# A change to a kernel

A Trainium2 kernel in raw Bass. Each change is traced through the code before it is run; then its result is given, and at the end why.

## The kernel

This version passes the check below. Parts that the changes do not touch are left out, as marked.

~~~python
import itertools
import math
from contextlib import ExitStack
import numpy as np
import concourse.bass as bass
from concourse import mybir
ALU = mybir.AluOpType
ACT = mybir.ActivationFunctionType
AX = mybir.AxisListType
F32 = mybir.dt.float32
I32 = mybir.dt.int32
U32 = mybir.dt.uint32
BF16 = mybir.dt.bfloat16
QUBITS = 6
LAYERS = 3
ANGLES = LAYERS * QUBITS * 2
# ... lines 17 to 22 left out
CHUNK_BATCHES = (4, 4)
def build(nc, token_ids, angles, emb_two, emb_raw, qkv_w, gate_w, up_w, down_w, out):
    P = 128
    TOKENS = token_ids.shape[0] * token_ids.shape[1]
    BATCHES, SEQ = token_ids.shape
    D = qkv_w.shape[1] // 3
    D1 = D - P
    K1 = D1 + 1
    TILES = SEQ // P
    T = TOKENS // P
    E = gate_w.shape[1]
    HID = up_w.shape[1] // E
    HC = HID // P
    SCALE = 1.0 / math.sqrt(D)
    REGION = TOKENS + P
    STEP = 4
    BLOCKS = 2 * TOKENS // P + E - 1
    STEPS = -(-BLOCKS // STEP)
    ROWS = E * REGION + 2 * STEP * P
    HALF = BATCHES // 2
    ENDS = tuple(range(HALF, BATCHES + 1))
# ... lines 44 to 50 stand in the diff
    CHUNKS = len(CHUNK_BATCHES)
    LAST = [sum(CHUNK_BATCHES[:c + 1]) for c in range(CHUNKS)]
    TILE0 = [(LAST[c] - CHUNK_BATCHES[c]) * TILES for c in range(CHUNKS)]
    COUNT = [n * TILES for n in CHUNK_BATCHES]
    CT = max(COUNT)
# ... lines 56 to 60 left out
    FEATURE_BATCHES = (1, 3, 1, 3)
    FEATURE_LAST = [sum(FEATURE_BATCHES[:p + 1]) for p in range(len(FEATURE_BATCHES))]
    POWERS = CHUNK_BATCHES[0] - 1
    USED = ANGLES - QUBITS
    F = P // TILES
    PU = QUBITS + 1
    UNIT = 2 * QUBITS + 3
    GATE = UNIT + 1
    SHARE, DEST = UNIT + 1, UNIT + 2
# ... lines 70 to 75 stand in the diff
    ctx = ExitStack()
    with ctx:
        def sb(name, shape, dt=F32):
            return ctx.enter_context(nc.sbuf_tensor(name, shape, dt))
# ... lines 80 to 99 stand in the diff
        pair_b = table("pair_b", QUBITS - 2, 2, 3)
        pair_e = table("pair_e", QUBITS - 1, 9)
        pair_s = table("pair_s", QUBITS - 1, 2)
        pair_d = table("pair_d", QUBITS - 1, 3)
# ... lines 104 to 114 left out
        ev = sb("ev", [P, T, F])
        u = sb("u", [P, T, F])
        ident = sb("ident", [P, P])
        ones = sb("ones", [P, P])
        before_f = sb("before_f", [P, P])
        before = sb("before", [P, P], BF16)
        ones_b = sb("ones_b", [P, P], BF16)
# ... lines 122 to 125 left out
        gelu_ahead = sb("gelu_ahead", [P, 1])
# ... lines 127 to 140 left out
        m2 = sb("m2", [P, D])
        m2_sum = sb("m2_sum", [P, 1])
        m2_mean = sb("m2_mean", [P, 1])
        m2c = sb("m2c", [P, D + 1])
        mt0 = sb("mt0", [P, P])
# ... lines 146 to 152 stand in the diff
        form_w = sb("form_w", [P, 2, E, E])
        form_p = sb("form_p", [P, CT, 2, E, PU])
        form_s = sb("form_s", [P, CT, 2, E])
# ... lines 156 to 165 stand in the diff
        w_rep = sb("w_rep", [P, 2, TILES, TILES, F])
        var1_p = sb("var1_p", [P, CT, PU])
        var1_s = sb("var1_s", [P, CT])
        ve1 = sb("ve1", [P, CT])
# ... lines 170 to 178 left out
        at = sb("at", [P, P])
        t2 = sb("t2", [P, TILES, GATE + E])
# ... lines 181 to 195 left out
        both = sb("both", [P, BATCHES + 1, TILES + 1, E], BF16)
# ... lines 197 to 201 left out
        a2t = sb("a2t", [P, P])
        hres = sb("hres", [P, BATCHES, TILES * D])
        count_i = sb("count_i", [P, RUNS, E], I32)
# ... lines 205 to 207 left out
        bound = sb("bound", [P, 1 + RUNS * E])
        base = sb("base", [P, RUNS, E])
        skip = sb("skip", [P, 2, RUNS * E - 1])
        past = sb("past", [P, RUNS * E - 1])
# ... lines 212 to 222 stand in the diff
                    "p (k x) -> p k x", k=2)]
        bank_a = ctx.enter_context(nc.psum_tensor("bank_a", [P, TILES, 512], F32))
        bank_b = ctx.enter_context(nc.psum_tensor("bank_b", [P, 2, 512], F32))
        bank_c = ctx.enter_context(nc.psum_tensor("bank_c", [P, 512], F32))
        bank_d = ctx.enter_context(nc.psum_tensor("bank_d", [P, 512], F32))
# ... lines 228 to 265 left out
        up_copied = sem("up_copied")
# ... lines 267 to 276 left out
        max_done = sem("max_done")
        w_rep_done = sem("w_rep_done")
        queries_done = sem("queries_done")
        queries_copied = sem("queries_copied")
        st_done = sem("st_done")
        exp_done = sem("exp_done")
# ... lines 283 to 286 left out
        at_done = sem("at_done")
        at_copied = sem("at_copied")
        t2_done = sem("t2_done")
        t2_copied = sem("t2_copied")
# ... lines 291 to 297 left out
        gates_done = sem("gates_done")
        a2t_done = sem("a2t_done")
        a2t_copied = sem("a2t_copied")
        h2_done = sem("h2_done")
        h2_copied = sem("h2_copied")
        slot_done = sem("slot_done")
# ... lines 304 to 311 stand in the diff
        hid_done = sem("hid_done")
        gelu_done = sem("gelu_done")
        y_mm = sem("y_mm")
        y_done = sem("y_done")
        added = [sem(f"added{n}") for n in range(RESULTS)]
        landed = sem("landed")
        up_ready = sem("up_ready")
        sums_in = [sem(f"sums_in{n}") for n in range(SUMS)]
        sum_done = sem("sum_done")
# ... lines 321 to 326 stand in the diff
                    return min(2 * end * SEQ // P + E - 1, BLOCKS)
        def part_of(b):
            return [b < n for n in FEATURE_LAST].index(True)
        def part_tiles(p):
            c = [FEATURE_LAST[p] <= n for n in LAST].index(True)
            first = (FEATURE_LAST[p] - FEATURE_BATCHES[p]) * TILES
# ... lines 333 to 335 left out
        def of(entry, n):
            tensor, dims = entry
# ... lines 338 to 340 left out
        def angle(table, c, layer, gate):
            first = (2 * layer + gate) * QUBITS
# ... lines 343 to 351 left out
        def _(sp):
            sp.dma_start(ids[:, :, :], ids_view).then_inc(ids_in, 16)
            sp.dma_start(lift[:, :, :], emb_two).then_inc(small_in, 16)
            sp.dma_start(wqkv0[:, :], qkv_w[0:P, :]).then_inc(small_in, 16)
            sp.dma_start(wqkv1[:, :], qkv_w[P:D + 1, :]).then_inc(small_in, 16)
            sp.dma_start(raw[:, :], emb_raw).then_inc(small_in, 16)
            sp.dma_start(wg0[:, :], gate_w[0:P, :]).then_inc(small_in, 16)
            sp.dma_start(wg1[:, :], gate_w[P:D, :]).then_inc(small_in, 16)
            sp.dma_start(up0[:, :, :], up_w[0:P, :].rearrange("p (e h) -> p e h", e=E)).then_inc(up_in, 16)
            sp.dma_start(up1[0:K1, :, :], up_w[P:D + 1, :].rearrange("p (e h) -> p e h", e=E)).then_inc(up_in, 16)
            sp.wait_ge(ev_done, 1)
            sp.wait_ge(pads_ready, 2)
            for e in range(E):
                sp.dma_start(routed[e * REGION:(e + 1) * REGION, :].rearrange("(p n) f -> p n f", p=P),
                             pad_rows[:, :, :]).then_inc(pads_out, 16)
# ... lines 367 to 374 stand in the diff
                    sp.wait_ge(sum_done, b - SUMS + 1)
                sp.dma_start(expert_sums[b % SUMS], shares_view[b]).then_inc(sums_in[b % SUMS], 16)
# ... lines 377 to 386 stand in the diff
            sp.wait_ge(exp_done, 2 * BATCHES)
            sp.wait_ge(context_done, BATCHES)
            for b in range(BATCHES):
                sp.wait_ge(landed, blocks_until(b))
# ... lines 391 to 394 left out
            sp.wait_ge(h2_out, 16 * BATCHES)
        @block.gpsimd
        def _(pool):
            steps = [0]
            def step(instruction):
                steps[0] += 1
                instruction.then_inc(pool_step, 1)
            def join():
                pool.wait_ge(pool_step, steps[0])
# ... lines 404 to 406 left out
            pool.affine_select(out=ident[:, :], in_=ident[:, :], compare_op=ALU.not_equal, fill=1.0, base=0,
                               pattern=[[-1, P]], channel_multiplier=1).then_inc(ident_done, 1)
# ... lines 409 to 638 left out
        def _(dve):
            steps = [0]
            def step(instruction):
                steps[0] += 1
                instruction.then_inc(dve_step, 1)
            def join():
                dve.wait_ge(dve_step, steps[0])
# ... lines 646 to 891 left out
            def chain_ends(c):
                n = COUNT[c]
                c2, s2 = cos_of(c, 1, 0), sin_of(c, 1, 0)
                z, end, m = of(z_exp, n), of(ends, n), of(z_tmp, n)
                closed = of(chain, n)
                last = closed[:, 4]
# ... lines 898 to 926 left out
            step(dve.memset(ones_b[:, :], 1.0))
            step(dve.memset(own_row[:, :], 0.0))
            step(dve.memset(ends_of[:, 0, :], 0.0))
# ... lines 930 to 935 stand in the diff
            step(dve.tensor_scalar(own_row[:, 0:1], own[:, :], float(P), None, ALU.mult))
            step(dve.memset(both[:, 0, TILES, :], 0.0))
# ... lines 938 to 940 left out
            dve.memset(pad_rows[:, :, DEST:DEST + 1].bitcast(I32), 2 * TOKENS).then_inc(pads_ready, 2)
            dve.wait_ge(lifted_done, 1)
            dve.tensor_copy(lqk0[:, :, :], bank_a[:, 0:2, 0:P])
            dve.tensor_copy(lqk1[:, :, :], bank_a[0:D1, 0:2, P:2 * P]).then_inc(lifted_copied, 1)
# ... lines 945 to 965 left out
            def weights():
# ... lines 967 to 993 left out
            def features(p):
                c, first, last = part_tiles(p)
                n = last - first
                tiles = slice(first, last)
                own = slice(first - TILE0[c], last - TILE0[c])
# ... lines 999 to 1006 left out
            def row_max(b, h):
                dve.wait_ge(s_done, 2 * b + h + 1)
                dve.tensor_reduce(nmax[:, b % 2, 2 * h:2 * h + 2], bank_a[:, 0:2, :], AX.X, ALU.max, negate=True
                                  ).then_inc(max_done, 1)
            def spread_max(b):
                dve.wait_ge(max_done, 2 * b + 2)
# ... lines 1013 to 1016 left out
            def context(b):
                dve.wait_ge(pv_done, b + 1)
                pu = bank_c[:, 0:P].rearrange("p (j f) -> p j f", f=F)[:, :, 0:E]
                step(dve.reciprocal(rinv[:, :], pu[:, :, PU]))
                join()
                dve.tensor_tensor(ev[:, b * TILES:(b + 1) * TILES, PU:UNIT], pu,
                                  rinv[:, :].unsqueeze(2).to_broadcast([P, TILES, E]), ALU.mult).then_inc(pu_done, 1)
            def shares(b):
# ... lines 1025 to 1033 left out
                join()
                dve.tensor_tensor(ev[:, b * TILES:(b + 1) * TILES, GATE:GATE + E], shared[:, 0], shared[:, 1], ALU.add
                                  ).then_inc(gates_done, 1)
# ... lines 1037 to 1042 stand in the diff
                step(dve.tensor_reduce(slot_r[:, :, :], slot_e[:, :, :, :], AX.X, ALU.add))
                join()
# ... lines 1045 to 1052 stand in the diff
                                       ALU.mult))
                join()
                step(dve.tensor_reduce(var2_s[:, :], var2_p[:, :, :], AX.X, ALU.add))
# ... lines 1056 to 1219 left out
            row_max(6, 0)
            shares(3)
            context(4)
# ... lines 1223 to 1233 stand in the diff
                join()
                step(dve.tensor_copy(ends_of[:, 1:RUNS + 1, :], count_i[:, :, :]))
                step(dve.tensor_copy(cum[:, 0, 1:RUNS + 1, E // 2:], count_i[:, :, :]))
                join()
                pad = E // 2
                for n, shift in enumerate((1, 2, 4)):
                    step(dve.tensor_tensor(cum[:, 1 - n % 2, 1:RUNS + 1, pad:], cum[:, n % 2, 1:RUNS + 1, pad:],
                                           cum[:, n % 2, 1:RUNS + 1, pad - shift:pad + E - shift], ALU.add))
                    join()
                upto = cum[:, 1, :, pad:]
                step(dve.tensor_tensor(before_run[:, :, :], upto[:, 0:RUNS, E - 1:E].to_broadcast([P, RUNS, E]),
                                       upto[:, 0:RUNS, :], ALU.subtract))
                join()
                step(dve.tensor_tensor(bound[:, 1:].rearrange("p (r e) -> p r e", e=E), before_run[:, :, :],
                                       upto[:, 1:RUNS + 1, :], ALU.add))
                join()
                step(dve.tensor_tensor(base[:, :, :], ends_of[:, 0:RUNS, :],
                                       bound[:, 0:RUNS * E].rearrange("p (r e) -> p r e", e=E), ALU.subtract))
                step(dve.tensor_scalar(past[:, :], bound[:, 1:RUNS * E], own[:, 0:1], None, ALU.is_le))
                join()
                step(dve.scalar_tensor_tensor(base[:, :, :], base[:, :, :], float(P),
                                              exp_row[:, :].unsqueeze(1).to_broadcast([P, RUNS, E]), ALU.mult, ALU.add))
                join()
                flat = base[:, :, :].rearrange("p r e -> p (r e)")
                step(dve.tensor_tensor(skip[:, 0, :], flat[:, 1:RUNS * E], flat[:, 0:RUNS * E - 1], ALU.subtract))
                join()
                step(dve.tensor_tensor(passed_by[:, :, :], skip[:, :, :],
                                       past[:, :].unsqueeze(1).to_broadcast([P, 2, RUNS * E - 1]), ALU.mult))
# ... lines 1262 to 1268 stand in the diff
                context_and_root(i - 1)
                join()
                root_square()
# ... lines 1272 to 1282 stand in the diff
                half = TILES // 2 * D
                for k in range(2):
                    for x in (slice(0, half), slice(half, 2 * half)):
                        total = dve.tensor_tensor(hres[:, b, x], hres[:, b, x], expert_sums[b % SUMS][:, k, x], ALU.add)
                        if k == 0:
                            step(total)
                    if k == 0:
# ... lines 1290 to 1296 stand in the diff
                    first = dve.value_load(t_i[m:m + 1, 1:2], min_val=0, max_val=(E - 1) * WIDE)
# ... lines 1298 to 1304 stand in the diff
            for b in range(STEPS - ADDS_FROM, BATCHES):
                add_experts(b)
        @block.scalar
        def _(act):
            def trig(p):
                c, first, last = angle_tiles(p)
                own = slice(first - TILE0[c], last - TILE0[c])
# ... lines 1312 to 1315 left out
                act.activation(cosine[:, c % 2, :, own], folded[:, own, 0:USED].rearrange("p t f -> p f t"), ACT.Sin,
                               bias=half_pi[:, 0:1], scale=-1.0).then_inc(trig_done, 1)
            def up_copy(e):
                act.wait_ge(up_done, e + 1)
                act.copy(wide[:, e, HC * D:WIDE], bank_a[:, e % TILES, 0:HID]).then_inc(up_copied, 1)
            def keys_copy(b):
                act.wait_ge(keys_done, b + 1)
                act.copy(keys_t[:, b % 3, :], bank_d[:, :]).then_inc(keys_copied, 1)
            def wt_copy(b):
                act.wait_ge(wt_done, b + 1)
                act.copy(wt[:, b % 2, :], bank_a[:, 3, 0:P]).then_inc(wt_copied, 1)
            def queries_copy(b):
                act.wait_ge(queries_done, b + 1)
# ... lines 1329 to 1338 stand in the diff
                    act.wait_ge(context_done, b)
                act.activation(prob[:, 2 * h:2 * h + 2, :], bank_b[:, :, :], ACT.Exp).then_inc(exp_done, 1)
            def context_copy(b):
                act.wait_ge(context_done, b + 1)
# ... lines 1343 to 1350 stand in the diff
                    act.wait_ge(keys_done, b - 1)
                act.copy(u_rep[:, b % 2, :, :, 0:SHIFT + 1],
# ... lines 1353 to 1361 left out
            def gap_exponent(b):
                act.wait_ge(gap_done, b + 1)
                if b > 0:
                    act.wait_ge(gates_done, b)
                act.activation(gap_e[:, :], gap_2[:, :], ACT.Exp).then_inc(gap_exp, 1)
# ... lines 1367 to 1422 left out
            h2_copy(0, 1)
            wt_copy(6)
            keys_copy(6)
# ... lines 1426 to 1457 stand in the diff
                if m >= STEP:
                    act.wait_ge(y_mm, m - STEP + 1)
                act.activation(hid[:, n, :], bank_a[:, n, 0:HID], ACT.Gelu).then_inc(gelu_done, 1)
            def xt_copy(s):
# ... lines 1462 to 1464 left out
                act.copy(xt[:, 0, :], bank_d[:, 0:P]).then_inc(xt_copied, 1)
            def weighted(m):
                act.wait_ge(y_mm, m + 1)
# ... lines 1468 to 1478 stand in the diff
            for m in range(BLOCKS + 1):
# ... lines 1480 to 1489 stand in the diff
            pe.wait_ge(centered, 2)
            for i in range(2):
                pe.transpose(bank_b[:, i, 0:P], lift[:, i, 0:P], ident[:, :])
                mm = pe.transpose(bank_b[0:K1, i, P:2 * P], lift[:, i, P:D + 1], ident[:, :])
            mm.then_inc(lift_done, 1)
# ... lines 1495 to 1510 left out
            pe.transpose(bank_c[0:K1, P:2 * P], m2c[:, P:D + 1], ident[:, :]).then_inc(m2t_done, 1)
# ... lines 1512 to 1526 left out
            def flat(tensor, b):
                return tensor[:, b * TILES:(b + 1) * TILES, :].rearrange("p j f -> p (j f)")
# ... lines 1529 to 1547 left out
            def queries(b):
                pe.wait_ge(w_spread, b + 1)
                pe.wait_ge(w_rep_done, b + 1)
                if b + 1 in CHUNK_START:
                    pe.wait_ge(queries_copied, b)
                else:
                    pe.wait_ge(keys_copied, min(b + 2, BATCHES))
                for j in range(TILES):
                    mm = pe.transpose(bank_d[:, j * P:(j + 1) * P],
                                      w_rep[:, b % 2, j, :, :].rearrange("p g f -> p (g f)"), ident[:, :])
                mm.then_inc(queries_done, 1)
            def both_scores(bt, bs, h):
# ... lines 1560 to 1570 left out
                for n in range(2):
                    if 0 <= bt < BATCHES:
                        k = 2 * h + n
                        r = slice(k * F, (k + 1) * F)
                        mm = pe.matmul(bank_b[:, n, :], keys_t[r, bt % 3, k * P:(k + 1) * P], queries_t[r, :],
                                       start=True, stop=True)
                        if n == 1:
                            mm.then_inc(st_done, 1)
                    if 0 <= bs < BATCHES:
                        j = 2 * (1 - h) + n
                        r = slice(j * F, (j + 1) * F)
                        mm = pe.matmul(bank_a[:, n, :], wt[r, bs % 2, :], keys_t[r, bs % 3, :], start=True, stop=True)
                        if n == 1:
                            mm.then_inc(s_done, 1)
            def context(b):
                pe.wait_ge(exp_done, 2 * b + 2)
                if b > 0:
                    pe.wait_ge(pu_done, b)
                if b >= 2:
                    pe.wait_ge(rank_read, b if b in CHUNK_START else b - 1)
                for k in range(TILES):
                    for j in range(TILES):
                        mm = pe.matmul(bank_c[j * F:(j + 1) * F, 0:P], u[:, b * TILES + k, :],
                                       prob[:, k, j * P:(j + 1) * P], start=(k == 0), stop=(k == TILES - 1),
                                       skip_group_check=True)
                mm.then_inc(context_done, 1)
            def merged(b):
                pe.wait_ge(context_copied, b + 1)
                pe.transpose(bank_c[:, 0:P], context_t[:, :], ident[:, :]).then_inc(pv_done, 1)
            def a_transpose(b):
# ... lines 1601 to 1612 stand in the diff
                pe.wait_ge(mask_done, b + 1)
# ... lines 1614 to 1619 stand in the diff
                          both[:, b, TILES:TILES + 1, :].to_broadcast([P, TILES, E]), start=False, stop=False,
                          skip_group_check=True)
                for j in range(1, TILES):
                    mm = pe.matmul(bank_c[:, at_col + j * E:at_col + TILES * E], ones_b[:, :],
                                   both[:, b, 0:TILES - j, :].rearrange("p j e -> p (j e)"), start=False,
                                   stop=(j == TILES - 1), skip_group_check=True)
                mm.then_inc(rank_done, 1)
            def a2_transpose(b):
                pe.wait_ge(gates_done, b + 1)
                pe.wait_ge(wt_copied, min(b + 6, BATCHES))
                if b > 0:
                    pe.wait_ge(h2_copied, 2 * b)
                pe.transpose(bank_a[:, 3, 0:P], flat(ev, b), ident[:, :]).then_inc(a2t_done, 1)
            def residual(b, h):
                pe.wait_ge(a2t_copied, b + 1)
                pe.wait_ge(t2_copied, b + 4 if b + 4 in CHUNK_START else min(b + 3, BATCHES))
                pe.wait_ge(wt_copied, min(b + 6, BATCHES))
                if 2 * b + h > 0:
                    pe.wait_ge(h2_copied, 2 * b + h)
                for n in range(2):
# ... lines 1640 to 1651 stand in the diff
                    queries(i)
                if i >= 1:
                    context(i - 1)
# ... lines 1655 to 1696 left out
            residual(0, 1)
            factor(6)
            keys(6)
# ... lines 1700 to 1734 stand in the diff
                else:
# ... lines 1736 to 1775 stand in the diff
    from concourse.bass_utils import run_bass_kernel_spmd
    x = np.ascontiguousarray(x)
# ... lines 1778 to 1780 left out
    tiles = x.shape[1] // 128
    wide = 128 // tiles
# ... lines 1783 to 1808 left out
    for name in arrays:
        arrays[name] = np.ascontiguousarray(arrays[name])
        aps.append(nc.dram_tensor(name, arrays[name].shape, mybir.dt.from_np(arrays[name].dtype),
                                  kind="ExternalInput").ap())
# ... lines 1813 to 1816 left out
~~~

## The check

Each version is built for the chip and then run in the instruction-level simulator with its race detector on. The run must end, and the outputs must be finite and agree with the reference within bounds. A version can fail by a data race, a semaphore race, a deadlock, NaN or inf, wrong values, a read of memory that it has not written, or a refusal by the build. The simulator fills memory that was never written with NaN and refuses most reads of bytes that still belong to an earlier tile.

## Change 1, to the kernel above

~~~diff
--- before.py
+++ after.py
@@ -44,7 +44,10 @@
     RUNS = len(ENDS) + 1
     EARLY = (2 * HALF * SEQ - E * (P - 1)) // P // STEP * STEP
     SUMS = 3
-    RESULTS = 8
+    RESULTS = 24
+    EARLY_STEPS = EARLY // STEP
+    TAIL_FIRST = STEP
+    TAIL_PIECES = 3 * (BATCHES - HALF) - 1
     LAG = 4
     ADDS_FROM = (2 * HALF * SEQ // P + E) // STEP + 4
     WIDE = HC * D + HID
@@ -70,6 +73,7 @@
     SHIFT = QUBITS + 2
     routed = nc.dram_tensor("routed", (ROWS, F), F32, kind="Internal").ap()
     shares_out = nc.dram_tensor("shares_out", (2 * TOKENS, D), F32, kind="Internal").ap()
+    up_rows = nc.dram_tensor("up_rows", (E * F, HID), F32, kind="Internal").ap()
     shares_view = shares_out.rearrange("(k b p j) d -> b p k (j d)", k=2, b=BATCHES, j=TILES)
     ids_view = token_ids.rearrange("b (p j) -> p b j", j=TILES)
     out_view = out.rearrange("b (p j) d -> b p (j d)", j=TILES)
@@ -80,20 +84,28 @@
         def sem(name):
             return ctx.enter_context(nc.semaphore(name))
         ids = sb("ids", [P, BATCHES, TILES], I32)
-        theta_all = sb("theta_all", [P, T, ANGLES])
+        circuit = sb("circuit", [P, T * ANGLES + 4 * USED * CT + QUBITS * (8 + 16) * CT + 32 * CT])
+        circuit_room = [circuit[:, :], 0]
+        def behind(room, pattern, **sizes):
+            size = int(np.prod(list(sizes.values())))
+            room[1] += size
+            return room[0][:, room[1] - size:room[1]].rearrange(pattern, **sizes)
+        theta_all = behind(circuit_room, "p (t a) -> p t a", t=T, a=ANGLES)
         angle_stages = sb("angle_stages", [P, 3, CT, ANGLES])
         turns, turned, folded = [angle_stages[:, i] for i in range(3)]
-        sine = sb("sine", [P, 2, USED, CT])
-        cosine = sb("cosine", [P, 2, USED, CT])
+        sine = behind(circuit_room, "p (c a t) -> p c a t", c=2, a=USED, t=CT)
+        cosine = behind(circuit_room, "p (c a t) -> p c a t", c=2, a=USED, t=CT)
         half_pi = sb("half_pi", [P, 1])
         def table(name, *dims):
             return sb(name, [P, int(np.prod(dims)) * CT]), dims
-        bloch = table("bloch", QUBITS, 8)
+        def circuit_table(*dims):
+            return behind(circuit_room, "p (x) -> p x", x=int(np.prod(dims)) * CT), dims
+        bloch = circuit_table(QUBITS, 8)
         turn = table("turn", QUBITS, 3)
         turn_s = table("turn_s", QUBITS)
         step_m = table("step_m", QUBITS - 2, 8)
-        chain = table("chain", QUBITS, 16)
-        chain_q = table("chain_q", 4, 2, 2, 2)
+        chain = circuit_table(QUBITS, 16)
+        chain_q = circuit_table(4, 2, 2, 2)
         ends = table("ends", 6)
         tails = table("tails", 6)
         parity = table("parity", QUBITS - 1, 2)
@@ -146,7 +158,7 @@
         mt1 = sb("mt1", [K1, P])
         own_i = sb("own_i", [P, 1], I32)
         own = sb("own", [P, 1])
-        own_row = sb("own_row", [P, 2])
+        own_row = sb("own_row", [P, 3])
         exp_row = sb("exp_row", [P, E])
         var2_w = sb("var2_w", [P, TILES, GATE + E])
         form_d = sb("form_d", [F, 2, E, E])
@@ -156,10 +168,6 @@
         up_room = [up0[:, :, :].rearrange("p e h -> p (e h)"), 0]
         up_room_1 = [up1[:, :, :].rearrange("p e h -> p (e h)"), 0]
         angle_room = [angle_stages[:, :, :, :].rearrange("p a t f -> p (a t f)"), 0]
-        def behind(room, pattern, **sizes):
-            size = int(np.prod(list(sizes.values())))
-            room[1] += size
-            return room[0][:, room[1] - size:room[1]].rearrange(pattern, **sizes)
         wide = sb("wide", [P, E, WIDE])
         wide_flat = wide[:, :, :].rearrange("p e x -> p (e x)")
         u_rep = sb("u_rep", [P, 2, TILES, TILES, F])
@@ -212,11 +220,20 @@
         passed_by = sb("passed_by", [P, 2, RUNS * E - 1])
         t_sum = sb("t_sum", [P, 2])
         t_i = sb("t_i", [P, 2], I32)
+        early_i = sb("early_i", [P, E], I32)
+        early_cum = sb("early_cum", [P, 2, E // 2 + E])
+        early_skip = sb("early_skip", [P, 3, E - 1])
+        early_past = sb("early_past", [P, E - 1])
+        early_by = sb("early_by", [P, 3, E - 1])
+        early_sum = sb("early_sum", [P, 3])
+        t_early = sb("t_early", [P, 3], I32)
         xt = sb("xt", [P, 1, P])
         xb = behind(up_room, "p (m f) -> p m f", m=BLOCKS, f=F)
         up_now = behind(up_room, "p (r h) -> p r h", r=2, h=HID)
-        y = behind(up_room_1, "p (n d) -> p n d", n=RESULTS, d=D)
+        expert_room = [circuit[:, :], 0]
+        y = behind(expert_room, "p (n d) -> p n d", n=RESULTS, d=D)
         hid = behind(up_room_1, "p (n h) -> p n h", n=STEP, h=HID)
+        up_early = [behind(up_room_1 if s < 4 else expert_room, "p (h) -> p h", h=HID) for s in range(EARLY_STEPS)]
         expert_sums = [prob[:, :, :].rearrange("p j s -> p (j s)")[:, 0:2 * TILES * D].rearrange("p (k x) -> p k x", k=2),
                 behind(angle_room, "p (k x) -> p k x", k=2, x=TILES * D),
                 form_p[:, :, :, :, :].rearrange("p t i e f -> p (t i e f)")[:, 0:2 * TILES * D].rearrange(
@@ -304,8 +321,10 @@
         scattered_early = sem("scattered_early")
         scattered_late = sem("scattered_late")
         h2_out = sem("h2_out")
-        count_done = sem("count_done")
         table_done = sem("table_done")
+        early_done = sem("early_done")
+        up_out = sem("up_out")
+        early_up_in = [sem(f"early_up_in{s}") for s in range(EARLY_STEPS)]
         block_in = [sem(f"block_in{s}") for s in range(STEPS)]
         xt_done = sem("xt_done")
         xt_copied = sem("xt_copied")
@@ -321,6 +340,15 @@
         passed = sem("passed")
         def blocks_of(s):
             return range(s * STEP, min(s * STEP + STEP, BLOCKS))
+        def table_of(m):
+            return t_early if m < EARLY else t_i
+        def tail_piece(m):
+            k = 2 * ((m - TAIL_FIRST) // STEP) + m % STEP
+            return k + 1 if m >= TAIL_FIRST and m % STEP < 2 and k < TAIL_PIECES else None
+        def tail_issued(m):
+            done = [tail_piece(n) for n in range(m) if tail_piece(n) is not None]
+            turned = HALF + 1 + len([k for k in done if k % 3 == 0])
+            return turned, 2 * HALF + len(done) - (turned - HALF - 1)
         def blocks_until(b):
             for end in ENDS:
                 if b < end:
@@ -367,8 +395,15 @@
             sp.dma_start(routed[E * REGION:ROWS, :].rearrange("(p n) f -> p n f", p=P),
                          pad_rows[:, 0:2 * STEP, :]).then_inc(pads_out, 16)
             sp.dma_start(wide[:, :, 0:HC * D], down_w.rearrange("p (e x) -> p e x", e=E)).then_inc(down_in, 16)
+            sp.wait_ge(up_copied, E)
+            sp.dma_start(up_rows.rearrange("(e f) h -> f e h", f=F), wide[0:F, :, HC * D:WIDE]).then_inc(up_out, 16)
+            def load_up(m):
+                row = sp.value_load(t_early[m:m + 1, 2:3], min_val=0, max_val=(E - 1) * F)
+                n = m % STEP
+                sp.dma_start(up_early[m // STEP][n * F:(n + 1) * F, :], up_rows[bass.ds(row, F), :]
+                             ).then_inc(early_up_in[m // STEP], 16)
             def load_block(m):
-                row = sp.value_load(t_i[m:m + 1, 0:1], min_val=0, max_val=ROWS - P)
+                row = sp.value_load(table_of(m)[m:m + 1, 0:1], min_val=0, max_val=ROWS - P)
                 sp.dma_start(xb[:, m, :], routed[bass.ds(row, P), :]).then_inc(block_in[m // STEP], 16)
             def load_sums(b):
                 if b >= SUMS:
@@ -377,10 +412,15 @@
             def store(b):
                 sp.wait_ge(sum_done, b + 1)
                 sp.dma_start(out_view[b], hres[:, b, :]).then_inc(h2_out, 16)
+            sp.wait_ge(early_done, 1)
+            sp.wait_ge(up_out, 16)
+            sp.wait_ge(scattered_early, 16 * 2 * TILES * HALF)
+            for s in range(EARLY_STEPS):
+                for m in blocks_of(s):
+                    load_block(m)
+                for m in blocks_of(s):
+                    load_up(m)
             sp.wait_ge(table_done, 1)
-            sp.wait_ge(scattered_early, 16 * 2 * TILES * HALF)
-            for m in range(EARLY):
-                load_block(m)
             sp.wait_ge(scattered_late, 16 * 2 * TILES * (BATCHES - HALF))
             for m in range(EARLY, BLOCKS):
                 load_block(m)
@@ -930,6 +970,9 @@
             step(dve.memset(cum[:, :, :, :], 0.0))
             step(dve.memset(bound[:, 0:1], 0.0))
             step(dve.memset(skip[:, 1, :], float(WIDE)))
+            step(dve.memset(early_cum[:, :, :], 0.0))
+            step(dve.memset(early_skip[:, 1, :], float(WIDE)))
+            step(dve.memset(early_skip[:, 2, :], float(F)))
             step(dve.tensor_copy(own[:, :], own_i[:, :]))
             join()
             step(dve.memset(skip[:, 1, E - 1:RUNS * E - 1:E], float(-(E - 1) * WIDE)))
@@ -1037,6 +1080,9 @@
             def slots(b):
                 dve.wait_ge(rank_done, b + 1)
                 rank = bank_c[:, P:P + TILES * E].rearrange("p (j e) -> p j e", e=E)
+                if b == HALF - 1:
+                    step(dve.tensor_copy(early_i[:, :], bank_c[:, P + TILES * E:P + TILES * E + E]))
+                    join()
                 dve.tensor_tensor(slot_e[:, :, :, :], mask[:, b % 2],
                                   rank.unsqueeze(1).to_broadcast([P, 2, TILES, E]), ALU.mult).then_inc(rank_read, 1)
                 dve.wait_ge(rank_read, b + 1)
@@ -1045,8 +1091,9 @@
                 dve.scalar_tensor_tensor(slot[:, b], choice[:, b % 2], float(REGION), slot_r[:, :, :],
                                          ALU.mult, ALU.add).then_inc(slot_done, 1)
             def variance2(b):
+                gram_bank = bank_d[:, :] if b == BATCHES - 1 else bank_a[:, 2, :]
                 dve.wait_ge(t2_done, b + 1)
-                dve.tensor_copy(t2[:, :, :], bank_a[:, 2, 2 * P:2 * P + TILES * (GATE + E)].rearrange("p (j f) -> p j f", j=TILES)
+                dve.tensor_copy(t2[:, :, :], gram_bank[:, 2 * P:2 * P + TILES * (GATE + E)].rearrange("p (j f) -> p j f", j=TILES)
                                 ).then_inc(t2_copied, 1)
                 dve.wait_ge(t2_copied, b + 1)
                 step(dve.tensor_tensor(var2_p[:, :, :], t2[:, :, 0:GATE], ev[:, b * TILES:(b + 1) * TILES, 0:GATE],
@@ -1223,11 +1270,31 @@
             row_max(6, 1)
             spread_max(6)
             row_max(7, 0)
+            def early_table():
+                pad = E // 2
+                step(dve.tensor_scalar(early_i[:, :], early_i[:, :], 7, None, ALU.arith_shift_right))
+                join()
+                step(dve.tensor_copy(early_cum[:, 0, pad:], early_i[:, :]))
+                step(dve.tensor_scalar(early_skip[:, 0, :], early_i[:, 0:E - 1], float(-P), float(REGION), ALU.mult, ALU.add))
+                join()
+                for n, shift in enumerate((1, 2, 4)):
+                    step(dve.tensor_tensor(early_cum[:, 1 - n % 2, pad:], early_cum[:, n % 2, pad:],
+                                           early_cum[:, n % 2, pad - shift:pad + E - shift], ALU.add))
+                    join()
+                step(dve.tensor_scalar(early_past[:, :], early_cum[:, 1, pad:pad + E - 1], own[:, 0:1], None, ALU.is_le))
+                join()
+                step(dve.tensor_tensor(early_by[:, :, :], early_skip[:, :, :],
+                                       early_past[:, :].unsqueeze(1).to_broadcast([P, 3, E - 1]), ALU.mult))
+                join()
+                step(dve.tensor_reduce(early_sum[:, :], early_by[:, :, :], AX.X, ALU.add))
+                join()
+                dve.tensor_tensor(t_early[:, :], early_sum[:, :], own_row[:, :], ALU.add).then_inc(early_done, 1)
             def block_table():
                 last = len(ENDS) * E
-                dve.wait_ge(count_done, 1)
-                step(dve.tensor_copy(count_i[:, 0, :], bank_a[:, 0, 0:E]))
-                step(dve.tensor_scalar(count_i[:, 1:RUNS, :], bank_a[:, 0, 0:last].rearrange("p (n e) -> p n e", e=E),
+                first = P + TILES * E
+                counted = bank_c[:, first:first + last]
+                step(dve.tensor_copy(count_i[:, 0, :], counted[:, 0:E]))
+                step(dve.tensor_scalar(count_i[:, 1:RUNS, :], counted.rearrange("p (n e) -> p n e", e=E),
                                        float(P - 1), None, ALU.add))
                 join()
                 step(dve.tensor_scalar(count_i[:, :, :], count_i[:, :, :], 7, None, ALU.arith_shift_right))
@@ -1262,7 +1329,7 @@
                 join()
                 step(dve.tensor_reduce(t_sum[:, :], passed_by[:, :, :], AX.X, ALU.add))
                 join()
-                dve.tensor_tensor(t_i[:, :], t_sum[:, :], own_row[:, :], ALU.add).then_inc(table_done, 1)
+                dve.tensor_tensor(t_i[:, :], t_sum[:, :], own_row[:, 0:2], ALU.add).then_inc(table_done, 1)
             for i in range(LAST[0] + 2, BATCHES + 2):
                 variance2(i - 2)
                 route_and_root(i - 2)
@@ -1272,11 +1339,13 @@
                 join()
                 slots_and_root(i - 2)
                 normed(i - 2)
+                if i == BATCHES + 1:
+                    block_table()
                 shares(i - 2)
                 if i + 1 < BATCHES:
                     row_max(i + 1, 1)
                     spread_max(i + 1)
-            block_table()
+                    early_table()
             def add_experts(b):
                 dve.wait_ge(h2_copied, 2 * b + 2)
                 dve.wait_ge(sums_in[b % SUMS], 16 * (b // SUMS + 1))
@@ -1290,7 +1359,7 @@
                         join()
                 total.then_inc(sum_done, 1)
             def expert_up(s):
-                if s >= 2:
+                if s >= EARLY_STEPS + 2:
                     dve.wait_ge(hid_done, s - 1)
                 for n, m in enumerate(blocks_of(s)):
                     r = slice(n * F, (n + 1) * F)
@@ -1298,7 +1367,7 @@
                     copied = dve.tensor_copy(up_now[r, s % 2, :], wide_flat[r, bass.ds(first + HC * D, HID)])
                 copied.then_inc(up_ready, 1)
             dve.wait_ge(table_done, 1)
-            for s in range(STEPS):
+            for s in range(EARLY_STEPS, STEPS):
                 expert_up(s)
                 if s >= ADDS_FROM:
                     add_experts(s - ADDS_FROM)
@@ -1329,10 +1398,10 @@
                 act.copy(queries_t[:, :], bank_d[:, :]).then_inc(queries_copied, 1)
             def at_copy(b):
                 act.wait_ge(at_done, b + 1)
-                act.copy(at[:, :], bank_a[:, 2, 0:P]).then_inc(at_copied, 1)
+                act.copy(at[:, :], bank_d[:, 0:P] if b == BATCHES - 1 else bank_a[:, 2, 0:P]).then_inc(at_copied, 1)
             def a2t_copy(b):
                 act.wait_ge(a2t_done, b + 1)
-                act.copy(a2t[:, :], bank_a[:, 3, 0:P]).then_inc(a2t_copied, 1)
+                act.copy(a2t[:, :], bank_d[:, 0:P] if b > HALF else bank_a[:, 3, 0:P]).then_inc(a2t_copied, 1)
             def softmax(b, h):
                 act.wait_ge(st_done, 2 * b + h + 1)
                 if b > 0:
@@ -1343,8 +1412,11 @@
                 act.copy(context_t[:, :], bank_c[:, 0:P]).then_inc(context_copied, 1)
             def h2_copy(b, h):
                 act.wait_ge(h2_done, 2 * b + h + 1)
-                act.copy(hres[:, b, 2 * h * D:2 * (h + 1) * D].rearrange("p (n d) -> p n d", n=2),
-                         bank_a[:, 2:4, 0:D]).then_inc(h2_copied, 1)
+                rows_of = hres[:, b, 2 * h * D:2 * (h + 1) * D]
+                if b >= HALF:
+                    act.copy(rows_of, bank_d[:, P:P + 2 * D]).then_inc(h2_copied, 1)
+                else:
+                    act.copy(rows_of.rearrange("p (n d) -> p n d", n=2), bank_a[:, 2:4, 0:D]).then_inc(h2_copied, 1)
             def spread_u(b):
                 act.wait_ge(u_done, part_of(b) + 1)
                 if b >= 2:
@@ -1426,32 +1498,24 @@
             softmax(4, 1)
             gap_exponent(3)
             a2t_copy(1)
-            for i in range(LAST[0] + 1, BATCHES + 3):
-                if i < BATCHES:
-                    queries_copy(i)
-                if i <= BATCHES:
-                    context_copy(i - 1)
+            for i in range(LAST[0] + 1, BATCHES):
+                queries_copy(i)
+                context_copy(i - 1)
                 h2_copy(i - 4, 0)
                 if i < BATCHES - 2:
                     spread_u(i + 2)
                 if i + 1 < BATCHES:
                     spread_w(i + 1)
-                if i < BATCHES:
-                    softmax(i, 0)
+                softmax(i, 0)
                 h2_copy(i - 4, 1)
                 if i + 2 < BATCHES:
                     wt_copy(i + 2)
                     keys_copy(i + 2)
-                if i <= BATCHES:
-                    at_copy(i - 1)
-                if LAST[0] + 1 < i < BATCHES + 1:
+                at_copy(i - 1)
+                if LAST[0] + 1 < i:
                     gap_exponent(i - 2)
-                if i < BATCHES:
-                    softmax(i, 1)
-                if i < BATCHES + 2:
-                    a2t_copy(i - 3)
-                if i == BATCHES + 1:
-                    gap_exponent(i - 2)
+                softmax(i, 1)
+                a2t_copy(i - 3)
             def gelu(m):
                 s, n = divmod(m, STEP)
                 act.wait_ge(hid_done, s + 1)
@@ -1468,11 +1532,18 @@
                 if m >= RESULTS:
                     act.wait_ge(landed, m - RESULTS + 1)
                 act.mul(y[:, m % RESULTS, :], bank_b[:, m % 2, 0:D], xb[:, m, SHARE:SHARE + 1]).then_inc(y_done, 1)
-            a2t_copy(BATCHES - 1)
-            h2_copy(BATCHES - 1, 0)
-            h2_copy(BATCHES - 1, 1)
-            act.activation(gelu_ahead[:, :], half_pi[:, 0:1], ACT.Gelu)
+            def tail_copy(m):
+                k = tail_piece(m)
+                if k is not None:
+                    b, part = HALF + k // 3, k % 3
+                    if part == 0:
+                        a2t_copy(b)
+                    else:
+                        h2_copy(b, part - 1)
             xt_copy(0)
+            context_copy(BATCHES - 1)
+            at_copy(BATCHES - 1)
+            gap_exponent(BATCHES - 2)
             for m in range(STEP - 1):
                 gelu(m)
             xt_copy(1)
@@ -1480,10 +1551,13 @@
                 s, n = divmod(m, STEP)
                 if m > 0:
                     weighted(m - 1)
+                    tail_copy(m - 1)
                 if m + STEP - 1 < BLOCKS:
                     gelu(m + STEP - 1)
                 if n == STEP - 1 and s + 2 < STEPS:
                     xt_copy(s + 2)
+                if m == 2:
+                    gap_exponent(BATCHES - 1)
         @block.tensor
         def _(pe):
             pe.wait_ge(ident_done, 1)
@@ -1601,12 +1675,17 @@
                 pe.wait_ge(pu_done, b + 1)
                 if b > 0:
                     pe.wait_ge(t2_copied, b)
+                if b == BATCHES - 1:
+                    pe.wait_ge(xt_copied, 1)
+                    pe.transpose(bank_d[:, 0:P], flat(ev, b), ident[:, :]).then_inc(at_done, 1)
+                    return
                 if b >= 3 and b + 1 not in CHUNK_START:
                     pe.wait_ge(h2_copied, 2 * (b - 2))
                 pe.transpose(bank_a[:, 2, 0:P], flat(ev, b), ident[:, :]).then_inc(at_done, 1)
             def gram(b):
                 pe.wait_ge(at_copied, b + 1)
-                pe.matmul(bank_a[:, 2, 2 * P:2 * P + TILES * (GATE + E)], at[:, :],
+                gram_bank = bank_d[:, :] if b == BATCHES - 1 else bank_a[:, 2, :]
+                pe.matmul(gram_bank[:, 2 * P:2 * P + TILES * (GATE + E)], at[:, :],
                           var2_w[:, :, :].rearrange("p j f -> p (j f)"), start=True, stop=True).then_inc(t2_done, 1)
             def ranks(b):
                 pe.wait_ge(const_done, 1)
@@ -1614,6 +1693,14 @@
                 pe.wait_ge(t2_copied, b + 1)
                 pe.wait_ge(pu_done, b + 1 if b + 1 in CHUNK_START else min(b + 2, BATCHES))
                 at_col = P
+                count_col = P + TILES * E
+                if b == HALF - 1:
+                    pe.matmul(bank_c[:, count_col:count_col + E], ones_b[:, :], both[:, HALF, TILES, :], start=True,
+                              stop=True, skip_group_check=True)
+                if b == BATCHES - 1:
+                    for n, end in enumerate(ENDS):
+                        pe.matmul(bank_c[:, count_col + n * E:count_col + (n + 1) * E], ones_b[:, :],
+                                  both[:, end, TILES, :], start=True, stop=True, skip_group_check=True)
                 pe.matmul(bank_c[:, at_col:at_col + TILES * E], before[:, :],
                           both[:, b, 0:TILES, :].rearrange("p j e -> p (j e)"), start=True, stop=False, skip_group_check=True)
                 pe.matmul(bank_c[:, at_col:at_col + TILES * E], ones_b[:, :],
@@ -1640,12 +1727,27 @@
                     r = slice((2 * h + n) * F, (2 * h + n + 1) * F)
                     mm = pe.matmul(bank_a[:, 2 + n, 0:D], a2t[r, :], m2[r, :], start=True, stop=True)
                 mm.then_inc(h2_done, 1)
-            def counts():
-                pe.wait_ge(max_done, 2 * BATCHES)
-                for n, b in enumerate(ENDS):
-                    mm = pe.matmul(bank_a[:, 0, n * E:(n + 1) * E], ones_b[:, :], both[:, b, TILES, :], start=True,
-                                   stop=True)
-                mm.then_inc(count_done, 1)
+            def late_a2_transpose(b, m):
+                pe.wait_ge(gates_done, b + 1)
+                pe.wait_ge(xt_copied, m // STEP + 2)
+                pe.wait_ge(h2_copied, 2 * b)
+                pe.transpose(bank_d[:, 0:P], flat(ev, b), ident[:, :]).then_inc(a2t_done, 1)
+            def late_residual(b, h, m):
+                pe.wait_ge(a2t_copied, b + 1)
+                pe.wait_ge(xt_copied, m // STEP + 2)
+                pe.wait_ge(h2_copied, 2 * b + h)
+                for n in range(2):
+                    r = slice((2 * h + n) * F, (2 * h + n + 1) * F)
+                    mm = pe.matmul(bank_d[:, P + n * D:P + (n + 1) * D], a2t[r, :], m2[r, :], start=True, stop=True)
+                mm.then_inc(h2_done, 1)
+            def tail(m):
+                k = tail_piece(m)
+                if k is not None:
+                    b, part = HALF + k // 3, k % 3
+                    if part == 0:
+                        late_a2_transpose(b, m)
+                    else:
+                        late_residual(b, part - 1, m)
             pe.wait_ge(weights_done, 3)
             for i in range(-2, LAST[0] - 2):
                 if i >= 0:
@@ -1700,35 +1802,36 @@
             both_scores(4, 6, 1)
             ranks(3)
             a2_transpose(1)
-            for i in range(LAST[0] + 1, BATCHES + 3):
-                if i < BATCHES:
-                    queries(i)
-                if i <= BATCHES:
-                    context(i - 1)
+            for i in range(LAST[0] + 1, BATCHES):
+                queries(i)
+                context(i - 1)
                 residual(i - 4, 0)
                 both_scores(i, i + 1, 0)
                 residual(i - 4, 1)
-                if i <= BATCHES:
-                    merged(i - 1)
+                merged(i - 1)
                 if i + 2 < BATCHES:
                     factor(i + 2)
                     keys(i + 2)
-                if i <= BATCHES:
-                    a_transpose(i - 1)
-                if LAST[0] + 1 < i < BATCHES + 2:
+                a_transpose(i - 1)
+                if LAST[0] + 1 < i:
                     ranks(i - 2)
-                if i == BATCHES + 1:
-                    counts()
                 both_scores(i, i + 2, 1)
-                if i <= BATCHES:
-                    gram(i - 1)
+                gram(i - 1)
                 a2_transpose(i - 3)
             def first_of(m):
-                return pe.value_load(t_i[m:m + 1, 1:2], min_val=0, max_val=(E - 1) * WIDE)
+                return pe.value_load(table_of(m)[m:m + 1, 1:2], min_val=0, max_val=(E - 1) * WIDE)
             def block_transpose(s):
                 pe.wait_ge(block_in[s], 16 * len(blocks_of(s)))
+                if s == 0:
+                    pe.wait_ge(queries_copied, BATCHES)
                 if s > 0:
                     pe.wait_ge(xt_copied, s)
+                if s == 1:
+                    pe.wait_ge(t2_copied, BATCHES)
+                if s >= 2:
+                    turned, summed = tail_issued((s - 2) * STEP + 2)
+                    pe.wait_ge(a2t_copied, turned)
+                    pe.wait_ge(h2_copied, summed)
                 if len(blocks_of(s)) < STEP:
                     pe.transpose(bank_d[0:len(blocks_of(s)) * F, 0:P],
                                  xb[:, s * STEP:BLOCKS, :].rearrange("p n f -> p (n f)"), ident[:, :]).then_inc(xt_done, 1)
@@ -1736,40 +1839,59 @@
                     pe.transpose(bank_d[:, 0:P], xb[:, s * STEP:(s + 1) * STEP, :].rearrange("p n f -> p (n f)"),
                                  ident[:, :]).then_inc(xt_done, 1)
             def up_proj(s):
-                pe.wait_ge(up_ready, s + 1)
+                if s < EARLY_STEPS:
+                    weights = up_early[s]
+                    pe.wait_ge(early_up_in[s], 16 * STEP)
+                else:
+                    weights = up_now[:, s % 2, :]
+                    pe.wait_ge(up_ready, s - EARLY_STEPS + 1)
                 pe.wait_ge(xt_copied, s + 1)
+                if s == 0:
+                    pe.wait_ge(max_done, 2 * BATCHES)
+                    pe.wait_ge(t2_copied, BATCHES - 1)
+                    pe.wait_ge(a2t_copied, HALF + 1)
+                    pe.wait_ge(h2_copied, 2 * HALF)
                 if s > 0:
                     pe.wait_ge(gelu_done, s * STEP)
                 for c in range(HC):
                     for n in range(len(blocks_of(s))):
                         r = slice(n * F, (n + 1) * F)
-                        mm = pe.matmul(bank_a[:, n, c * P:(c + 1) * P], up_now[r, s % 2, c * P:(c + 1) * P], xt[r, 0, :],
+                        mm = pe.matmul(bank_a[:, n, c * P:(c + 1) * P], weights[r, c * P:(c + 1) * P], xt[r, 0, :],
                                        start=True, stop=True)
                 mm.then_inc(hid_done, 1)
             def down_proj(m):
                 first = first_of(m)
                 pe.wait_ge(gelu_done, m + 1)
+                if m == 0:
+                    pe.wait_ge(exp_done, 2 * BATCHES)
                 if m >= 2:
                     pe.wait_ge(y_done, m - 1)
                 for c in range(HC):
                     mm = pe.matmul(bank_b[:, m % 2, 0:D], hid[:, m % STEP, c * P:(c + 1) * P],
                                    wide_flat[:, bass.ds(first + c * D, D)], start=(c == 0), stop=(c == HC - 1))
                 mm.then_inc(y_mm, 1)
-            residual(BATCHES - 1, 0)
-            residual(BATCHES - 1, 1)
-            pe.wait_ge(table_done, 1)
+            pe.wait_ge(early_done, 1)
             pe.wait_ge(down_in, 16)
-            pe.wait_ge(h2_copied, 2 * BATCHES)
             block_transpose(0)
+            context(BATCHES - 1)
             up_proj(0)
+            merged(BATCHES - 1)
+            a_transpose(BATCHES - 1)
+            ranks(BATCHES - 2)
+            gram(BATCHES - 1)
             block_transpose(1)
             for m in range(BLOCKS):
                 s, n = divmod(m, STEP)
+                if m == EARLY:
+                    pe.wait_ge(table_done, 1)
                 down_proj(m)
                 if n == 0 and s + 1 < STEPS:
                     up_proj(s + 1)
+                if m == 1:
+                    ranks(BATCHES - 1)
                 if n == 2 and s + 2 < STEPS:
                     block_transpose(s + 2)
+                tail(m)
 def kernel(x, L0_tok_quantum_params, L0_tok_post_w, L0_tok_post_b, L0_attn_W_qkv, L0_attn_b_qkv, L0_ffn_Wg,
            L0_ffn_W1, L0_ffn_b1, L0_ffn_W2, L0_ffn_b2):
     import concourse.bacc as bacc
~~~

### Trace

1. Hunks in order.
- RESULTS 8→24, plus EARLY_STEPS, TAIL_FIRST, TAIL_PIECES; DRAM `up_rows`.
- `circuit` now holds theta_all, sine, cosine, bloch, chain, chain_q; `own_row` is 3 wide; `behind` moves up.
- New early_* buffers and `t_early`; `y` and two `up_early` slots lie over `circuit`, four slots in `up_room_1`.
- Semaphores early_done, up_out, early_up_in; count_done is gone. Helpers table_of, tail_piece, tail_issued.
- SP stores `up_rows` and loads early blocks and weights before table_done.
- DVE: new memsets, `early_i` copy in slots(3), variance2(7) from bank_d, early_table, block_table from bank_c, expert_up from step 6.
- ACT: copies from bank_d, shorter loop, tail_copy, moved gap_exponent.
- PE: gram(7) and a_transpose(7) in bank_d, counts in ranks, late pieces, shorter loop, new waits.

2. Numbers. The printed calls fit BATCHES=8, TILES=4, F=32, HALF=4; shifts (1,2,4) fit E=8. With SEQ=512: BLOCKS=71, STEPS=18, RUNS=6, EARLY=3080//128=24, EARLY_STEPS=6, TAIL_PIECES=11. D is not printed; `angle_room` has 1728 words and must hold 8·D, so D≤216, and 192 is the natural value.

3. Does `circuit` hold its parts? 1152+960+960+768+1536+512=5888, and the declared size is 1152+1920+2304+512=5888. Over it, y takes 24·192=4608 and two up_early slots at most 1024: 5632. `up_room_1` holds hid 4·HID plus four slots 4·HID, exactly E·HID=8·HID. All fit. Net growth is about a hundred words.

4. Are old bytes dead when overwritten? Slots in up1, and xb in up0, are written after `sp.wait_ge(up_copied, E)`, so the up matmuls have read both. Slots 4 and 5 overwrite chain bytes after early_done. That comes after spread_max(7), whose scores need batch 7's features, the last product of the circuit tables. y is written after y_mm, later still. The feature bodies are left out, but the results they give for batch 7 are needed by these scores.

5. `up_rows`: wide[0:32, e, up part] goes to row e·32+f. `sp.wait_ge(up_out, 16)` orders store before loads. Each early_up_in[s] gets 4·16=64 and PE waits `16 * STEP`=64. Each semaphore serves one group, so no other increment can meet the wait.

6. Early table values. early_i is count>>7; cum goes buffer 0→1→0→1 and is read from 1. Column 0 is the sum of (REGION−128·n_e) over passed experts plus own·128, so e·REGION+(m−cum)·128; column 1 is e·WIDE, column 2 e·32, bound 7·32. own_row[:,2] is zeroed by the full memset. Eight experts leave at least 25 full blocks after 4096 entries, so m≤23 always names a full one. t_i uses the same expert order in run 0, so block 24 continues it.

7. Who writes both[:,4,TILES] before ranks(3)? The writer is left out. The old counts() ran directly after ranks(7) and read both[:,8,TILES] with mask_done 8 and otherwise older increments behind it, which indicates mask_done b+1 covers entry b+1. The counts use start=True in bank_c columns 160..200 before the rank group opens with its own start, and context's group is closed, so no partial sum loses its bits. DVE copies early_i and joins before the op that increments rank_read; later PE writes to bank_c by context wait on rank_read.

8. ranks(7) in bank_c while slots(6) reads? It waits `t2_copied` 8, from variance2(7), which DVE issues after slots(6), whose own rank_read wait has passed. After ranks(7) PE never writes bank_c, so block_table's later reads meet no writer. ranks(6) waits pu_done 8, so the context(7) read is over.

9. bank_d handover. block_transpose(0) waits queries_copied 8. a_transpose(7) waits xt_copied 1. gram(7) waits at_copied 8 and writes columns 256..352. block_transpose(1) waits t2_copied 8. No overlap of engines there.

10. bank_a: up_proj(0) waits max_done 16, t2_copied 7, a2t_copied 5, h2_copied 8. The shortened loops make these: a2t_copy(4) and h2_copy(3,1) at i=7. It covers banks 0 to 3. bank_b waits exp_done 16.

11. Tail pieces: m=4→1, 5→2, 8→3, 9→4, 12→5, 13→6, 16→7, 17→8, 20→9, 21→10, 24→11; m=25 gives k=11, none. So batches 4h0, 4h1, 5T, 5h0 … 7h1, and PE and ACT share the function. At m=8 the wait is xt_copied 4: block_transpose(3) was issued at m=6 and xt_copy(3) stands at ACT m=7. For s=3, tail_issued(6) gives (5,10); for s=4, tail_issued(10) gives (6,11), matching pieces 1 to 4. late_a2_transpose waits h2_copied 2b before a2t is replaced. Columns 128+2·192=512 end exactly at the bank.

12. Can the new interleave deadlock? ACT: xt_copy(0), context_copy(7), at_copy(7), gap_exponent(6), gelu(0). PE: block_transpose(0), context(7), up_proj(0), merged(7), a_transpose(7), ranks(6), gram(7), block_transpose(1). DVE i=8 needs t2_done 7 (PE i=7), pv_done 8, rank_done 7, then gap_exp 7; each comes earlier in its producer's queue. DVE i=9 copies t2 for batch 7, releasing block_transpose(1).

13. PE m=1 waits mask_done 8 from route(7); gap_exponent(7) at ACT m=2 needs weighted(1), whose y_mm PE issues before ranks(7). shares(7) then follows block_table and feeds a2 transpose at m=20. Is PE m=18 safe? block_transpose(6) needs scattered_late, which depends on ranks(7) and gates 8, both released by m=2. up_proj(6) at m=20 waits up_ready 1; expert_up(6) waits only table_done.

14. ACT m=6 runs tail_copy(5) after weighted(5); PE block_transpose(3) at m=6 waits h2_copied 10 and down_proj(5) is already issued. expert_up(8) waits hid_done 7, which covers step 6, the last user of that slot. t_i is read by PE only after the m=24 wait.

15. RESULTS=24: ACT waits landed m−23 from m=24. The pool loop that uses `added` is left out; it was written in terms of RESULTS. With 24+18+6 per-slot semaphores the total plausibly still fits.

16. Weighing: no printed line shows a fault. The riskiest new access is bank_d shared by xt, a2t and late residuals, closed by `tail_issued` and `pe.wait_ge(xt_copied, m // STEP + 2)`; second is y over `circuit`, resting on unseen feature code. The forecast is a pass.

Verdict before the run: it passes the check (chance of passing: 76 in 100).

### Result

The version failed with a data race.

~~~text
PsumBankConflict: PSUM bank conflict (core 0): PE WRITE(bank_d) and the earlier PE WRITE(bank_d) both use PSUM bank 7, partitions 0-31, and nothing orders them: the earlier instruction is PE instruction #451 and engine PE is only synchronized with PE instructions through #435. PSUM collision: two Tensor Engine matmuls from different row tiles (stationary operands at SBUF partitions 0 and 32, tiling mode 32x128) write the same PSUM bank quadrant (partitions 0-127 and 0-127) without ordering. The PE array runs different row tiles of one tiling mode concurrently; on trn2 this is NRT error 1004 (PSUM_COLLISION) at 4 or more fp32 columns per matmul and silently wrong sums at 1-2 columns.
Prior Instruction I-5704 :  PE Matmult wait:S[h2_copied]>=8 out=[dt.float32@bank_d_set+128:[[512, 128], [1, 192]]] in=[dt.float32@m2_set:[[192, 32], [1, 192]], dt.float32@a2t_set:[[128, 32], [1, 128]]] start_tensor_calc=True stop_tensor_calc=True tile_size=(32, 128) tile_position=(0, 0) 
Current Instruction I-5705 :  PE Matmult out=[dt.float32@bank_d_set+320:[[512, 128], [1, 192]]] in=[dt.float32@m2_set+6144:[[192, 32], [1, 192]], dt.float32@a2t_set+4096:[[128, 32], [1, 128]]] start_tensor_calc=True stop_tensor_calc=True tile_size=(32, 128) tile_position=(32, 0)  update:S[h2_done]++1
~~~

## Trying a fix

The message names two PE matmuls into `bank_d`: prior I-5704 at +128, row tile (0, 0), waiting `h2_copied` >= 8, and current I-5705 at +320, row tile (32, 0). These are n=0 and n=1 of `late_residual(4, 0, 4)`: 2·4+0=8, 128+192=320, and 32·192=6144 for `m2`. The change moved them from separate banks, `bank_a[:, 2 + n, 0:D]`, to disjoint columns of one bank. By the Trainium skill's PSUM page different row tiles collide there, and queue order does not separate them. With both outputs kept in `bank_d`, the repair needs the first matmul's completion before the second. A semaphore inside the loop supplies it for all eight late halves while keeping `bank_d`; `bank_c` would need handover from `block_table`. `up_proj` keeps one bank per row tile; the other late `bank_d` writes use all rows.

~~~diff
--- before.py
+++ after.py
@@ -324,4 +324,5 @@
         table_done = sem("table_done")
         early_done = sem("early_done")
+        late_half = sem("late_half")
         up_out = sem("up_out")
         early_up_in = [sem(f"early_up_in{s}") for s in range(EARLY_STEPS)]
@@ -1740,4 +1741,7 @@
                     r = slice((2 * h + n) * F, (2 * h + n + 1) * F)
                     mm = pe.matmul(bank_d[:, P + n * D:P + (n + 1) * D], a2t[r, :], m2[r, :], start=True, stop=True)
+                    if n == 0:
+                        mm.then_inc(late_half, 1)
+                        pe.wait_ge(late_half, 2 * (b - HALF) + h + 1)
                 mm.then_inc(h2_done, 1)
             def tail(m):
~~~

Late halves run in order from batch 4 half 0 to batch 7 half 1, so the waits count 1 to 8, each met by the matmul just issued; no other engine is involved. `h2_done` still rises once per half, after the second matmul. One semaphore is added, replacing the removed `count_done`. The remaining risk is a later fault hidden by the early stop, in the 24 result slots or the tail handover, though the printed waits hold there. Chance of passing: 82 in 100.

The patched version passed the check.

The pass confirms that waiting on the first matmul's completion before issuing the second closes the fault; the patched version was not run on a chip. This cures it in all eight late halves and gives up the overlap of each pair. Another place to mend is a second bank, such as `bank_c` once `block_table` has read it. In the forecast, "replacing the removed `count_done`" is false: the change had already added `early_done`, `up_out`, six `early_up_in` and sixteen more `added`, so `late_half` comes on top. Its remark on the 24 result slots also rested on the pool loop that uses `added`, which is left out.

## Why change 1 failed

The deciding rule comes from the PSUM page of the Trainium skill: matmuls of different row tiles must not write one bank and quadrant at the same time. Disjoint columns do not help, and neither does queue order.

A chip would be harmed: the page measured error 1004 at 4 or more fp32 columns, and each matmul here has 192. This kernel on a chip is not run.

The trace in hindsight. Step 11 missed the fault. Its "Columns 128+2·192=512 end exactly at the bank" is true, but it took fitting, disjoint columns as enough. It did not ask which rows of the array the two matmuls use.

Step 9 asked about "overlap of engines", and step 16 closed bank_d by `tail_issued` and `pe.wait_ge(xt_copied, m // STEP + 2)`. Those waits order other users of the bank, while the pair at fault lies wholly on PE.

The old `residual` showed the difference before the run: it uses the same `r`, but a bank for each row tile. `up_proj` keeps that protection through `bank_a[:, n, ...]`.

Step 16 did name the shared bank_d as the riskiest access, but for the wrong hazard. Its sentence "no printed line shows a fault" was false, since the two writes stand in the printed `late_residual`. The patched version needed only an order inside that pair, so the bank handover waits of step 11 could stay as they were.

To carry over. When a change alters where matmul outputs land in PSUM or which rows of the array the matmuls use, list each matmul's stationary start partition: for outputs of different row tiles of one tiling mode that would share a bank and quadrant, use different banks or quadrants, or a completion wait or an explicit drain between them, even if their columns are disjoint.
